# Flamingo block: gated cross-attention followed by a gated feed-forward network

A Trainium2 kernel in raw Bass, and a series of changes to it. Each change is traced through the code, then its result is given.

The kernel projects context and tokens to keys, values and queries, runs masked attention, adds the gated result to `X`, and then applies a gated feed-forward network whose weights are formed on chip. Most fp32 matrix products are split into high and low parts and run as three PE passes, and most projections use a seven-product block scheme in `quad(q)`. SP carries the loads and stores, the PE multiplies and transposes, ACT makes high parts and copies out of PSUM, the Vector engine makes low parts and sums, and Pool prepares further sums. Buffers are placed at fixed offsets and PSUM banks are named by number, so nothing on different engines is ordered except by the written semaphore counts. Each engine walks the same loop of quads, attention pairs and FFN blocks, and waits for counts that the others raise.

## The inputs

The reference program's inputs, by name, type and shape:

~~~text
x: float32 [32, 64, 512]
ctx_4096: float32 [32, 64, 512]
g_xattn: float32 [1]
g_ffn: float32 [1]
L0_xattn_Wq: float32 [4096, 512]
L0_xattn_Wk: float32 [1024, 512]
L0_xattn_Wv: float32 [1024, 512]
L0_xattn_Wd: float32 [512, 4096]
L0_ffn_gate_w: float32 [1792, 512]
L0_ffn_gate_su: float32 [1792, 4]
L0_ffn_gate_sv: float32 [4, 512]
L0_ffn_up_w: float32 [1792, 512]
L0_ffn_up_su: float32 [1792, 4]
L0_ffn_up_sv: float32 [4, 512]
L0_ffn_down_w: float32 [512, 1792]
L0_ffn_down_su: float32 [512, 4]
L0_ffn_down_sv: float32 [4, 1792]
~~~

## The kernel

This version passes the check below. Parts that the changes do not touch are left out, as marked.

~~~python
from contextlib import ExitStack
import concourse.bass as bass
from concourse import mybir
F32 = mybir.dt.float32
F32R = mybir.dt.float32r
ALU = mybir.AluOpType
ACT = mybir.ActivationFunctionType
AX = mybir.AxisListType
P = 128
B, S, D = 32, 64, 512
T = B * S
TT = T // P
KC = D // P
HKV, G, DK = 8, 4, 128
C = 256
NCH = T // C
CB = C // S
CT = C // P
NU = HKV * NCH
HS = S // 2
NR = 2 * G
LR = S + HS
I = 1792
NJ = I // P
NP = 3 * NJ
R = 4
NTB = D // HS
SCALE = float(DK) ** -0.5
MASKED = -3.0e38
EPS = 1e-5
NB = 2
BT = T // (2 * NB)
NHP = HKV * G // 2
NV, NK = NCH, HKV // 2
Q0 = NV + NK
NQ = Q0 + NB * NHP
NW = NQ - NV
NF = NB * NJ
# ... lines 39 to 41 left out
def flamingo(nc, es, x, ctx_t, g_xattn, g_ffn, w1, wq, wd, wf, sf_l, sf_r, out):
    base = 16512
    def at(kib, name, shape, dt=F32):
        return nc.alloc_sbuf_tensor_at(name, shape, dt, offset=base + int(kib * 1024))
    def sem(name):
        return es.enter_context(nc.semaphore(name))
    def f32(ap):
        return ap.bitcast(F32)
    def f32r(ap):
        return ap.bitcast(F32R)
    kd = nc.dram_tensor("k_scratch", [HKV, NCH, P, C], F32).ap()
    vd = nc.dram_tensor("v_scratch", [HKV, NCH, P, CT, DK], F32).ap()
    qd = nc.dram_tensor("q_scratch", [HKV, NCH, P, 2, CB, 2, S], F32).ap()
    ed = nc.dram_tensor("ffn_eff_scratch", [NP, P, D], F32).ap()
    td = nc.dram_tensor("x2_scratch", [TT // 2, 2, NTB, HS, NTB // 4, HS], F32).ap()
# ... lines 57 to 109 left out
    X = at(23, "X", [P, TT, D])
# ... lines 111 to 139 left out
    banks = es.enter_context(nc.psum_tensor("bank", [P, 8, 512], F32))
# ... lines 141 to 151 left out
    d_e, d_eo, d_lr = sem("d_e"), sem("d_eo"), sem("d_lr")
    d_X, d_wd, d_out = sem("d_X"), sem("d_wd"), sem("d_out")
    d_q = [sem(f"d_q{n}") for n in range(2)]
    d_k = [sem(f"d_k{n}") for n in range(2)]
    d_v = [sem(f"d_v{n}") for n in range(2)]
    d_f, d_dn = sem("d_f"), sem("d_dn")
    g_const, g_pow, c_split, v_c0 = sem("g_const"), sem("g_pow"), sem("c_split"), sem("v_c0")
    v_c1 = sem("v_c1")
    g_t, g_s, g_wa, g_wd, g_xn = sem("g_t"), sem("g_s"), sem("g_wa"), sem("g_wd"), sem("g_xn")
    g_t2, g_fs, g_fw, g_dn, g_c22 = sem("g_t2"), sem("g_fs"), sem("g_fw"), sem("g_dn"), sem("g_c22")
    g_ct, g_cl, a_ch, v_ws, a_wvh, v_wvl = (sem("g_ct"), sem("g_cl"), sem("a_ch"), sem("v_ws"), sem("a_wvh"),
                                            sem("v_wvl"))
    p_k, p_xt, p_e = sem("p_k"), sem("p_xt"), sem("p_e")
    p_p = {n: sem(f"p_p{n}") for n in range(1, 8)}
    p_st, p_o, p_y = sem("p_st"), sem("p_o"), sem("p_y")
    p_f = {n: sem(f"p_f{n}") for n in range(1, 8)}
    p_yf = sem("p_yf")
    v_xt2, d_xt2, d_xb2 = sem("v_xt2"), sem("d_xt2"), sem("d_xb2")
    a_c0, a_chi, a_k, a_w1, a_tanh = sem("a_c0"), sem("a_chi"), sem("a_k"), sem("a_w1"), sem("a_tanh")
    a_xn2 = sem("a_xn2")
    a_xt, a_xhi, a_wa, a_s1, a_s5, a_c11 = (sem("a_xt"), sem("a_xhi"), sem("a_wa"), sem("a_s1"), sem("a_s5"),
                                            sem("a_c11"))
    a_lr, a_wd, a_exp, a_o = sem("a_lr"), sem("a_wd"), sem("a_exp"), sem("a_o")
# ... lines 175 to 186 left out
    LOADS = [0, 1, 2, 3, *range(1, NCH)]
    E_GAP = (NV - 1, NV)
    E_AT = {q: m for m, q in enumerate(q for q in range(NQ) if q not in E_GAP)}
    E_MOVE = E_AT[NV + 1]
    STATS = {q: m for m, q in enumerate((0, 3, 5, 7, 11, 15, 19, 23))}
    APPLY, COLUMNS, X_SPLIT = ({q + n: m for q, m in STATS.items()} for n in range(1, 4))
    WD_FIRST = range(NQ - 8, NQ - 4)
    WV_ORDER = (0, 4, 3, 2, 1, 5, 6)
    def c_load(j):
        return j + 3 if j else 0
    def c_buffer(i):
        return c_raw[i % 2] if i else c_first
    def by_block(ap):
        return ap.rearrange("p k (b h s) -> p k h b s", h=2, s=HS)
    def rows_of(ap):
        return ap.rearrange("p k (b s) -> p k b s", s=HS)
    V_BUFFER = (0, 1, 0, 1, 0, 0, 0, 0)
# ... lines 204 to 212 left out
    def result(q, e, half):
        if q < NV:
            return v_st[V_BUFFER[q]][:, 4 * e:4 * e + 4, half, :]
        if q < Q0:
            return kq[q % 2][:, e, :, half * P:(half + 1) * P]
        return q_st[q % 2][:, :, 2 * half:2 * half + 2, e, :]
    def split(q, ap):
        if q < Q0:
            return ap.rearrange("p (n c) -> p n c", n=4)
        return ap.rearrange("p (n c s) -> p n c s", n=4, c=2)
    NWD = NU // 4
# ... lines 224 to 229 left out
    NPAIR = NU // 2
# ... lines 231 to 254 left out
    WD_LATE = {2 * k: (k, (0, 1)) for k in range(2, NWD)}
    WD_EARLY = {2 * k + 1: (k, (0, 1, 2, 3) if k == 1 else (2, 3)) for k in range(1, NWD)}
# ... lines 257 to 260 left out
    F_FIRST = NPAIR - 2
    def d_buffer(n):
        return 0 if n % 2 == 0 else 1 if n < 13 else 2
    def down_bank(n, k):
        return 4 + k % 4 if n < NF - 1 else (0, 1, 3, 4, 2, 5, 6, 7)[k]
    def ffn_tile(n, k):
        return 2 * (4 * (n // NJ) + k % 4) + k // 4
    block = es.enter_context(nc.Block())
    @block.sync
    def _(sp):
        def load_c(i):
            if 3 <= i < 6:
                sp.wait_ge(a_chi, i - 1)
                sp.wait_ge(c_split, i - 2)
            if i >= 6:
                sp.wait_ge(g_cl, 3 * (i - 4))
            sp.dma_start(c_buffer(i)[:, :, :], ctx_t[LOADS[i]]).then_inc(d_c[i % 2], 16)
        def store_k(c):
            for n in range(4):
                sp.wait_ge(a_k, 4 * c + n + 1)
                sp.dma_start(kd[:, c].rearrange("h p t -> p h t")[:, 2 * n:2 * n + 2, :],
                             k_st[:, 2 * n:2 * n + 2, :]).then_inc(d_ko[n], 16)
        def load_w1(part):
            i, j = W1_PARTS[part]
            to = wk_raw[:, i:j, :] if i < HKV else wv_raw[:, i - HKV:j - HKV, :]
            sp.dma_start(to, w1[i:j].rearrange("n p d -> p n d")).then_inc(d_w1[part], 16)
        def load_x(m):
            if m:
                sp.wait_ge(p_xt, 2 * m)
            sp.dma_start(x_st[:, :, :], x[2 * m:2 * m + 2].rearrange("n p d -> p n d")).then_inc(d_x, 16)
        def load_w(w):
            if w < 2:
                sp.wait_ge(v_wvl, 7)
                sp.wait_ge(d_vo[1], 16 * 2)
            elif w < 4:
                sp.wait_ge(p_p[3], NV)
            else:
                sp.wait_ge(g_wa, 3 * (w - 1))
            if w < NK:
                raw = w1[2 * w:2 * w + 2].rearrange("e p d -> p e d")
            else:
                g, ep = wq_pair(w)
                raw = wq[g][:, ep * 2 * D:(ep + 1) * 2 * D].rearrange("p (e d) -> p e d", e=2)
            sp.dma_start(w_raw[w_buffer(w)][:, :, :], raw).then_inc(d_wq[w % 2], 16)
        def load_lr(m):
            if m:
                sp.wait_ge(v_lr, 2 * m)
            if m == E_MOVE:
                sp.wait_ge(v_e, m)
            sp.dma_start(el_raw[m >= E_MOVE][:, :], sf_l[m]).then_inc(d_lr, 16)
            sp.dma_start(er_raw[m >= E_MOVE][:, :], sf_r[m]).then_inc(d_lr, 16)
        def load_e(m):
            if m:
                sp.wait_ge(v_e, m)
            if m == E_MOVE:
                sp.wait_ge(p_p[3], NV)
            sp.dma_start(e_raw[m >= E_MOVE][:, :], wf[m]).then_inc(d_e, 16)
        def store_e(m):
            sp.wait_ge(v_e, m + 1)
            sp.dma_start(ed[m], e_eff[:, :]).then_inc(d_eo, 16)
        def store_q(q):
            sp.wait_ge(a_c11, q + 1)
            sp.wait_ge(v_c22, q + 1)
            sp.wait_ge(v_c21, q + 1)
            sp.wait_ge(v_c12, q + 1)
            if q < NV:
                sp.dma_start(vd[:, q].rearrange("h p t d -> p h (t d)"),
                             v_st[V_BUFFER[q]][:, :, :, :].rearrange("p h t d -> p h (t d)")).then_inc(d_vo[V_BUFFER[q]], 16)
                return
            w = q - NV
            if w < NK:
                for e in range(2):
                    sp.dma_start(kd[2 * w + e, NCH // 2:].rearrange("a p t -> p a t"),
                                 kq[q % 2][:, e, :, :]).then_inc(d_kq[w % 2], 16)
                return
            b, (g, ep) = block_of(q), wq_pair(w)
            sp.dma_start(qd[g, 4 * b:4 * b + 4, :, ep].rearrange("a p c e s -> p a (c e s)"),
                         q_st[q % 2][:, :, :, :, :].rearrange("p a c e s -> p a (c e s)")).then_inc(d_qo[w % 2], 16)
        def load_wd(k):
            if k:
                sp.wait_ge(g_wd, 4 * k)
            sp.dma_start(wd_raw[:, :, :], wd[k % HKV].rearrange("p (e d) -> p e d", e=G)).then_inc(d_wd, 16)
        def load_X(n):
            sp.dma_start(X[:, 4 * n:4 * n + 4, :], x[4 * n:4 * n + 4].rearrange("n p d -> p n d")).then_inc(d_X, 16)
# ... lines 345 to 353 left out
            sp.dma_start(k_sb[u % 2][:, :], kd[g, c]).then_inc(d_k[u % 2], 16)
        def load_v(u):
            g, c = second(u)
            if u >= 2:
                sp.wait_ge(p_o, u - 1)
            sp.dma_start(v_sb[u % 2][:, :, :], vd[g, c]).then_inc(d_v[u % 2], 16)
        sp.dma_start(c_first[:, :2, :], ctx_t[0][:, :2, :]).then_inc(d_c0, 16)
        load_w1(0)
        sp.dma_start(c_first[:, 2:, :], ctx_t[0][:, 2:, :]).then_inc(d_c1, 16)
        for part in range(1, 5):
            load_w1(part)
        load_c(1)
        for part in range(5, len(W1_PARTS)):
            load_w1(part)
# ... lines 368 to 379 left out
        store_k(3)
        def quad_dmas(q):
            w = q - NV
            m = E_AT[q] if q in E_AT else 0
            if q:
                store_q(q - 1)
            if m:
                store_e(m - 1)
                load_e(m)
            if q + 6 < len(LOADS):
                load_c(q + 6)
            if q in E_AT and m + 1 < NP:
                load_lr(m + 1)
            if q in (NV - 4, NV - 3):
                load_w(q - NV + 4)
            if w == 0:
                load_w(2)
            if 0 <= w and w + 3 < NW:
                load_w(w + 3)
# ... lines 399 to 449 left out
        def load_down(n):
            if n:
                sp.wait_ge(g_dn, n)
            sp.dma_start(dn_raw[:, :], ed[3 * (n % NJ) + 2]).then_inc(d_dn, 16)
        for p in range(3, NPAIR):
# ... lines 455 to 466 left out
            if p == NPAIR - 4:
                sp.wait_ge(d_eo, 16 * NP)
                for n in range(2):
                    sp.wait_ge(d_qo[n], 16 * NB * NHP // 2)
# ... lines 471 to 477 left out
        for n in range(1, NF):
# ... lines 479 to 481 left out
            if n - 1 in TURN2:
                turn_columns(TURN2[n - 1])
            if n == NJ + 2:
                sp.wait_ge(v_yf, 8 * NJ)
                sp.dma_start(out[:TT // 2].rearrange("n p d -> p n d"), X[:, :TT // 2, :]).then_inc(d_out, 16)
        load_down(NF - 1)
        for k in range(8):
            sp.wait_ge(v_yf, 8 * (NF - 1) - 3 + k + 1)
            t = ffn_tile(NF - 1, k)
            sp.dma_start(out[t], X[:, t, :]).then_inc(d_out, 16)
        sp.wait_ge(d_out, 16 * 9)
    @block.tensor
    def _(pe):
        def three_pass(to, pairs, start=True, stop=True, onto=False):
            n = 0
            for (ah, al), (bh, bl) in pairs:
                for a, b in ((ah, bh), (ah, bl), (al, bh)):
                    last = pe.matmul(to, a, b, start=(start and n == 0), stop=(stop and n == 3 * len(pairs) - 1),
                                     skip_group_check=onto)
                    n += 1
            return last
        def keys(c):
            p = c % 2
            if c:
                pe.wait_ge(a_chi, c + 1)
                pe.wait_ge(c_split, c)
            for h in range(HKV):
                to = bank[h // 2][:, (h % 2) * C:(h % 2 + 1) * C]
                if c == 0:
                    pe.wait_ge(v_wk, h + 1)
                if h % 2 == 0 and c:
                    pe.wait_ge(a_k, 4 * c + h // 2 - 3)
                pairs = [((wk_hi[:, h, k, :], wk_lo[:, h, k, :]), (c_hi[p][:, k, :], c_lo[p][:, k, :]))
                         for k in range(KC)]
                if c == 0 and h == 0:
                    pe.wait_ge(v_c0, 1)
                    three_pass(to, pairs[:2], stop=False)
                    pe.wait_ge(v_c1, 1)
                    last = three_pass(to, pairs[2:], start=False)
                else:
                    last = three_pass(to, pairs)
                if h % 2:
                    last.then_inc(p_k, 1)
        def columns(m):
            for p in range(2):
# ... lines 527 to 529 left out
                for k in range(KC):
                    last = pe.transpose(f32r(bank[4 + p][:, k * P:(k + 1) * P]), x_cols[:, p, k * P:(k + 1) * P],
                                        ident_r[:, :])
                last.then_inc(p_xt, 1)
        def effective(m):
            pe.wait_ge(v_lr, 2 * (m + 1))
            pe.wait_ge(a_lr, 2 * (m + 1))
            if m:
                pe.wait_ge(v_e, m)
            pe.matmul(bank[7][:, :], el[:96, :], er[:96, :], start=True, stop=True).then_inc(p_e, 1)
        pe.wait_ge(v_ident, 1)
        for c in range(NCH // 2):
            keys(c)
        def product(q, n, to, a, b, onto=False):
            w, s = q - NV, q % 4
            if q < NV:
                pairs = [((cc[:, s, 0, b, k, :], cc[:, s, 1, b, k, :]), (wv_hi[:, a, k, :], wv_lo[:, a, k, :]))
                         for k in range(2)]
                out = bank[to][:, :]
            else:
# ... lines 550 to 552 left out
                out = bank[to][:, :].rearrange("p (s t) -> p s t", s=4)
            three_pass(out, pairs, start=not onto, onto=onto).then_inc(p_p[n], 1)
        def quad(q):
            if q == 0:
                pe.wait_ge(v_wvl, 7)
                pe.wait_ge(a_k, 4 * NCH // 2 - 3)
            else:
                pe.wait_ge(a_c11, q)
            if q < NV:
                pe.wait_ge(a_ch, 3 * (q + 1))
                pe.wait_ge(g_cl, 3 * (q + 1))
            else:
                pe.wait_ge(a_wa, 3 * (q - NV + 1))
                pe.wait_ge(g_wa, 3 * (q - NV + 1))
            if q >= Q0:
                pe.wait_ge(a_xhi, 4 * (block_of(q) + 1))
                pe.wait_ge(v_xlo, 4 * (block_of(q) + 1))
            product(q, 1, 0, 0, 0)
            if q:
                pe.wait_ge(v_t2, q)
            else:
                pe.wait_ge(a_k, 4 * NCH // 2 - 2)
            product(q, 6, 1, 4, 4)
            if q:
                pe.wait_ge(v_c12, q)
            else:
                pe.wait_ge(a_k, 4 * NCH // 2 - 1)
            product(q, 5, 2, 3, 3)
            if q in COLUMNS:
                columns(COLUMNS[q])
            if q:
                pe.wait_ge(v_c21, q)
            else:
                pe.wait_ge(a_k, 4 * NCH // 2)
            product(q, 4, 3, 2, 6)
            pe.wait_ge(a_s1, q + 1)
            product(q, 2, 0, 1, 1, onto=True)
            pe.wait_ge(v_t1, q + 1)
            product(q, 7, 1, 5, 5, onto=True)
            if q in E_AT:
                effective(E_AT[q])
            pe.wait_ge(a_s5, q + 1)
            product(q, 3, 2, 6, 2, onto=True)
# ... lines 596 to 695 left out
        def ffn_product(n, number, to, a, b, onto=False):
            blk = n // NJ
            lo = x2_lo_last[:, :, 0] if blk == 1 and b == 6 else x2_lo[blk][:, :, b]
            three_pass(bank[to][:, :].rearrange("p (s t) -> p s t", s=4),
                       [((wf_hi[:, a, k, :], wf_lo[:, a, k, :]), (x2_hi[blk][:, :, b, k, :], lo[:, :, k, :]))
                        for k in range(2)], start=not onto, onto=onto).then_inc(p_f[number], 1)
        def gate_up(n):
            if n % NJ == 0:
# ... lines 704 to 731 left out
        def down(n):
# ... lines 733 to 735 left out
            for k in range(8):
# ... lines 737 to 739 left out
                if n == NF - 1:
# ... lines 741 to 744 left out
                    elif k == 3:
                        pe.wait_ge(v_yf, 8 * n - 3)
                    elif k >= 5:
                        pe.wait_ge(a_yf, k - 4)
                elif 8 * n + k >= 4:
                    pe.wait_ge(v_yf, 8 * n + k - 3)
                else:
                    pe.wait_ge(v_y, 2 * (NU - 2) + k + 1)
                to = bank[down_bank(n, k)][:, :]
                pe.matmul(to, d_hi[b][:, half, cols], dn_hi[n == NF - 1][:, :], start=True, stop=False)
                pe.matmul(to, d_hi[b][:, half, cols], dn_lo[n == NF - 1][:, :], start=False, stop=False)
                pe.matmul(to, d_lo[b][:, half, cols], dn_hi[n == NF - 1][:, :], start=False, stop=True).then_inc(p_yf, 1)
        gate_up(0)
        for i in range(2 * NU - 4, 2 * NU):
            output(i)
        gate_up(1)
# ... lines 761 to 766 left out
    def _(a):
        def chi(c):
            a.wait_ge(d_c[c % 2], 16 * ((c + 1) // 2))
            if c >= 2:
                a.wait_ge(p_k, 4 * (c - 1))
            a.activation(c_hi[c % 2][:, :, :], c_buffer(c)[:, :, :], ACT.Copy).then_inc(a_chi, 1)
        def wv_hi_of(n):
            k = WV_ORDER[n]
            if k < 3:
                part = {0: 0, 1: 2, 2: 6}[k]
                a.wait_ge(d_w1[5 + part // 2], 16)
                raw = wv_raw[:, part:part + 2, :]
            else:
# ... lines 780 to 782 left out
        def keys_out(c):
            for n in range(4):
                a.wait_ge(p_k, 4 * c + n + 1)
                if c:
                    a.wait_ge(d_ko[n], 16 * c)
                a.activation(k_st[:, 2 * n:2 * n + 2, :], bank[n][:, :].rearrange("p (h t) -> p h t", h=2),
                             ACT.Copy).then_inc(a_k, 1)
                if 1 <= c <= 2 and 4 * (c - 1) + n < 7:
                    wv_hi_of(4 * (c - 1) + n)
        def c_combinations(j):
            s, raw = j % 4, by_block(c_buffer(c_load(j))[:, :, :])
            if j == 0:
                a.wait_ge(d_c0, 16)
                a.wait_ge(d_c1, 16)
            else:
                a.wait_ge(d_c[c_load(j) % 2], 16 * ((c_load(j) + 1) // 2))
            a.wait_ge(g_ct, 4 * (j + 1))
            if 1 <= j <= 3:
                a.wait_ge(p_k, 4 * NCH // 2)
                if j == 3:
                    for n in range(4):
                        a.wait_ge(d_ko[n], 16 * NCH // 2)
            if j >= 4:
                a.wait_ge(p_p[3], j - 3)
            a.activation(rows_of(cc[:, s, 0, 0:2, :, :].rearrange("p n k t -> p (n k) t")), raw[:, :, 0],
                         ACT.Copy).then_inc(a_ch, 1)
            a.activation(rows_of(cc[:, s, 0, 2, :, :]), raw[:, 2:, 1], ACT.Copy).then_inc(a_ch, 1)
            a.activation(cc[:, s, 0, 3:7, :, :], ct[:, :, :, :], ACT.Copy).then_inc(a_ch, 1)
        def apply1(m):
            a.wait_ge(g_nm, m + 1)
            for p in range(2):
                a.activation(x_st[:, p, :], x_st[:, p, :], ACT.Identity, bias=shift[:, p:p + 1],
                             scale=rstd[:, p:p + 1]).then_inc(a_xn, 1)
        def x_columns(m):
            a.wait_ge(p_xt, 2 * m + 1)
            if m:
                a.wait_ge(v_xlo, m)
            a.activation(xb[:, 1:3, :, :], bank[4][:, :].rearrange("p (n k t) -> p n k t", n=2, k=2),
                         ACT.Copy).then_inc(a_xt, 1)
            a.wait_ge(p_xt, 2 * m + 2)
            a.activation(xb[:, 0:4:3, :, :], bank[5][:, :].rearrange("p (n k t) -> p n k t", n=2, k=2),
                         ACT.Copy).then_inc(a_xt, 1)
        def x_hi(m):
            a.wait_ge(g_t, 4 * (m + 1))
            if m < 2:
                a.wait_ge(v_wvl, 7)
                a.wait_ge(p_k, 4 * NCH // 2)
                a.wait_ge(g_cl, 3)
            else:
                a.wait_ge(p_p[3], NV if m < 4 else Q0)
            a.activation(xc[m // 4][:, m % 4, 0, :, :, :], xb[:, 1:8, :, :], ACT.Copy).then_inc(a_xhi, 1)
        def left_hi(w):
            p, raw, sums = w % 2, w_raw[w_buffer(w)], ws[w_buffer(w)]
            a.wait_ge(d_wq[p], 16 * (w // 2 + 1))
            if w == 0:
                a.wait_ge(g_cl, 3 * NCH)
            elif w == 1:
                a.wait_ge(p_p[3], NV)
            else:
                a.wait_ge(p_p[3], NV + w - 1)
            a.activation(wa_hi[p][:, 0:2, :, :].rearrange("p n k d -> p (n k d)"), raw[:, 0, :],
                         ACT.Copy).then_inc(a_wa, 1)
            a.activation(wa_hi[p][:, 2, :, :].rearrange("p k d -> p (k d)"), raw[:, 1, D // 2:],
                         ACT.Copy).then_inc(a_wa, 1)
            a.wait_ge(g_s, 4 * (w + 1))
            a.activation(wa_hi[p][:, 3:7, :, :], sums[:, :, :, :], ACT.Copy).then_inc(a_wa, 1)
        def lr_hi(m):
            a.wait_ge(d_lr, 32 * (m + 1))
            if m:
                a.wait_ge(p_e, m)
            a.activation(el[:, :], el_raw[m >= E_MOVE][:, :], ACT.Copy).then_inc(a_lr, 1)
            a.activation(er[:, :], er_raw[m >= E_MOVE][:, :], ACT.Copy).then_inc(a_lr, 1)
        def quad(q):
            w = q - NV
            if -1 <= w < NW - 1 and q < NQ - 1:
                left_hi(w + 1)
            a.wait_ge(p_p[1], q + 1)
            if q:
                a.wait_ge(v_t2, q)
            a.activation(s1[:, :], bank[0][:, :], ACT.Copy).then_inc(a_s1, 1)
            if q == 0:
                lr_hi(0)
            a.wait_ge(p_p[5], q + 1)
            if q:
                a.wait_ge(v_c22, q)
            a.activation(s5[:, :], bank[2][:, :], ACT.Copy).then_inc(a_s5, 1)
            if q in X_SPLIT:
                x_hi(X_SPLIT[q])
            if q in COLUMNS:
                x_columns(COLUMNS[q])
            a.wait_ge(p_p[2], q + 1)
            if 2 <= q < NV:
                a.wait_ge(d_vo[V_BUFFER[q]], 16 * v_stored(q))
            if q == NV:
                a.wait_ge(d_vo[0], 16 * V_BUFFER.count(0))
            if 2 <= w < NK + 2:
                a.wait_ge(d_kq[w % 2], 32 * (w // 2))
            if w >= NK + 2:
                a.wait_ge(d_qo[w % 2], 16 * ((w - NK) // 2))
            a.activation(result(q, 0, 0), split(q, bank[0][:, :]), ACT.Copy).then_inc(a_c11, 1)
            if q + 2 < NCH:
                c_combinations(q + 2)
            if q + 1 in E_AT:
                lr_hi(E_AT[q + 1])
            if q in APPLY:
                apply1(APPLY[q])
            if q == NQ - 2:
                exponentials(0)
        def output_hi(k, e):
            if e == 0:
# ... lines 893 to 895 left out
                if k == 1:
                    a.wait_ge(p_p[3], NQ)
                    a.wait_ge(v_e, NP)
            a.activation(wd_hi[k % 2][:, e, :], wd_raw[:, e, :], ACT.Copy).then_inc(a_wd, 1)
        def exponentials(p):
            a.wait_ge(g_sub, 2 * p + 2)
            a.activation(prob_of(p)[:, :, :], prob_of(p)[:, :, :], ACT.Exp, scale=SCALE).then_inc(a_exp, 1)
        def out_hi(u):
            a.wait_ge(p_o, u // 2 * 2 + 2)
            if u % 2:
                a.wait_ge(v_o, 2 * u)
            if u >= 2:
                a.wait_ge(p_y, 2 * u - 2)
            for n in range(2):
                a.activation(o_hi[u % 2][:, :, n * P:(n + 1) * P].rearrange("p e (b s) -> p b e s", b=2),
                             banks[:, value_bank(u) + 2 * n:value_bank(u) + 2 * n + 2, value_columns(u)].rearrange(
                                 "p b (e s) -> p b e s", e=G), ACT.Copy).then_inc(a_o, 1)
# ... lines 913 to 919 left out
        def x2_hi_of(m):
# ... lines 921 to 927 left out
            if m == 7:
                a.wait_ge(p_yf, 8 * 12)
            a.activation(x2_hi[blk][:, s].rearrange("p n k t -> p (n k) t"),
                         xb2[:, 1:8, :, :].rearrange("p n k t -> p (n k) t"), ACT.Copy).then_inc(a_x2hi, 1)
# ... lines 932 to 948 left out
        def down_hi(n):
            a.wait_ge(d_dn, 16 * (n + 1))
            if 0 < n < NF - 1:
                a.wait_ge(p_yf, 8 * n)
            a.activation(dn_hi[n == NF - 1][:, :], dn_raw[:, :], ACT.Copy).then_inc(a_dn, 1)
        def d_hi_of(n, half):
            a.wait_ge(v_m, 2 * n + half + 1)
            if n >= 2:
                a.wait_ge(p_yf, 8 * (n - 1))
            if n == 13:
                a.wait_ge(v_x2lo, 12)
            a.activation(d_hi[d_buffer(n)][:, half, :], bank[2 * half][:, :], ACT.Copy).then_inc(a_d, 1)
        def scaled(k):
            n = NF - 2
            a.wait_ge(p_yf, 8 * n + k + 1)
            if k == 5:
                a.wait_ge(v_m, 2 * NF - 1)
# ... lines 966 to 970 left out
            a.activation((f1, ft1, ft2)[k - 5][:, :], bank[down_bank(n, k)][:, :], ACT.Copy,
                         scale=tg[:, 1:2]).then_inc(a_yf, 1)
        def ffn(n):
            a.wait_ge(p_f[1], n + 1)
# ... lines 975 to 997 left out
            if n == NF - 1:
                scaled(7)
            if n in SUMS2:
                x2_hi_of(SUMS2[n])
            if n < NF - 1:
                down_hi(n)
        a.wait_ge(d_c0, 16)
        a.activation(c_hi[0][:, :2, :], c_first[:, :2, :], ACT.Copy).then_inc(a_c0, 1)
        for n in range(HKV):
            if n == 1:
                a.wait_ge(d_c1, 16)
                a.activation(c_hi[0][:, 2:, :], c_first[:, 2:, :], ACT.Copy).then_inc(a_chi, 1)
            a.wait_ge(d_w1[n // 2 + 1 if n else 0], 16)
            a.activation(wk_hi[:, n, :, :].rearrange("p k d -> p (k d)"), wk_raw[:, n, :], ACT.Copy).then_inc(a_w1, 1)
        chi(1)
        keys_out(0)
        chi(2)
        c_combinations(0)
        a.wait_ge(d_g, 32)
        a.activation(tg[:, :], graw[:, :], ACT.Tanh).then_inc(a_tanh, 1)
        keys_out(1)
        chi(3)
# ... lines 1020 to 1050 left out
                for part in range(3):
                    gate_up_hi(0, part)
        for u in range(NU - 4, NU):
            out_hi(u)
        for n in range(NF):
            ffn(n)
    @block.vector
    def _(v):
        def c0_lo(half):
            part = slice(2 * half, 2 * half + 2)
            v.wait_ge(a_chi if half else a_c0, 1)
            v.tensor_tensor(c_lo[0][:, part, :], c_first[:, part, :], f32(c_hi[0][:, part, :]),
                            ALU.subtract).then_inc(v_c1 if half else v_c0, 1)
        def wv_sums():
            for part in range(5, 9):
                v.wait_ge(d_w1[part], 16)
            v.wait_ge(a_w1, HKV)
            v.wait_ge(v_wk, HKV)
            a11, a12, a21, a22 = (wv_raw[:, 2 * n:2 * n + 2, :] for n in range(4))
            v.tensor_tensor(wvs[:, 0], a21, a22, ALU.add).then_inc(v_ws, 1)
            v.tensor_tensor(wvs[:, 2], a11, a21, ALU.subtract).then_inc(v_ws, 1)
            v.wait_ge(v_ws, 1)
# ... lines 1073 to 1084 left out
        def ln_moments(n):
            v.wait_ge(v_bn, 2 * n + 2)
            if 1 <= n <= 12:
                v.wait_ge(g_nm, n)
            for p in range(2):
                v.bn_aggr(moments[:, p, :], bn[:, p, :]).then_inc(v_ln, 1)
            v.wait_ge(v_ln, 2 * n + 2)
            v.tensor_scalar(veps[:, :], moments[:, :, 1], EPS, None, ALU.add).then_inc(v_eps, 1)
            if n < 12:
                v.tensor_scalar(neg_mean[:, :], moments[:, :, 0], -1.0, None, ALU.mult).then_inc(v_nm, 1)
        def stats1(m):
            v.wait_ge(d_x, 16 * (m + 1))
            ln_bn(lambda p: x_st[:, p, :])
        def x_lo(m):
            v.wait_ge(a_xhi, m + 1)
            to = xc[m // 4][:, m % 4]
            v.tensor_tensor(to[:, 1], xb[:, 1:8, :, :], f32(to[:, 0]), ALU.subtract).then_inc(v_xlo, 1)
        def lr_lo(m):
            v.wait_ge(a_lr, 2 * (m + 1))
            n = m >= E_MOVE
            for to, raw, part in ((el, el_raw[n], slice(64, 96)), (er, er_raw[n], slice(32, 64))):
                v.tensor_tensor(to[part, :], raw[part, :], f32(to[part, :]), ALU.subtract).then_inc(v_lr, 1)
        def effective(m):
            v.wait_ge(p_e, m + 1)
            v.wait_ge(d_e, 16 * (m + 1))
            if m:
                v.wait_ge(d_eo, 16 * m)
            v.tensor_tensor(e_eff[:, :], bank[7][:, :], e_raw[m >= E_MOVE][:, :], ALU.mult).then_inc(v_e, 1)
        def quad(q):
            w = q - NV
            if q:
                v.wait_ge(v_c12, q)
            v.wait_ge(p_p[6], q + 1)
            v.wait_ge(a_s1, q + 1)
            v.tensor_tensor(t1[:, :], bank[1][:, :], s1[:, :], ALU.add).then_inc(v_t1, 1)
            if q == 0:
                lr_lo(0)
            if q in APPLY:
                if q - 1 not in X_SPLIT:
                    stats1(APPLY[q])
                ln_moments(APPLY[q])
            if q - 1 in X_SPLIT:
                x_lo(X_SPLIT[q - 1])
            if q == NQ - 2:
                maxima(0)
            if q == NQ - 1:
                inverse(0)
                maxima(1)
                probs_turned(0)
            v.wait_ge(p_p[7], q + 1)
            if q:
                v.wait_ge(v_c21, q)
            v.tensor_tensor(t2[:, :], bank[1][:, :], s1[:, :], ALU.add).then_inc(v_t2, 1)
            if q >= NQ - 2:
                effective(E_AT[q])
            v.wait_ge(v_t2, q + 1)
            v.wait_ge(a_s5, q + 1)
            if 2 <= q < NV:
                v.wait_ge(d_vo[V_BUFFER[q]], 16 * v_stored(q))
            if q == NV:
                v.wait_ge(d_vo[0], 16 * V_BUFFER.count(0))
            if 2 <= w < NK + 2:
                v.wait_ge(d_kq[w % 2], 32 * (w // 2))
            if w >= NK + 2:
                v.wait_ge(d_qo[w % 2], 16 * ((w - NK) // 2))
            v.tensor_tensor(result(q, 1, 1), split(q, t2[:, :]), split(q, s5[:, :]), ALU.add).then_inc(v_c22, 1)
            v.wait_ge(p_p[4], q + 1)
            v.tensor_tensor(result(q, 1, 0), split(q, t2[:, :]), split(q, bank[3][:, :]),
                            ALU.subtract).then_inc(v_c21, 1)
            v.wait_ge(p_p[3], q + 1)
            v.tensor_tensor(result(q, 0, 1), split(q, bank[2][:, :]), split(q, t1[:, :]), ALU.add).then_inc(v_c12, 1)
            if q in E_AT and q < NQ - 2:
                effective(E_AT[q])
            if q + 1 in E_AT:
                lr_lo(E_AT[q + 1])
            if q in STATS and q in X_SPLIT:
                stats1(STATS[q])
            if q == NQ - 2:
                sums(0)
        def turned(u):
            v.wait_ge(p_st, u + 1)
            v.transpose(prob_of(u // 2)[:, u % 2 * G:(u % 2 + 1) * G, :].rearrange("p n k -> p (n k)"),
                        bank[score_bank(u)][:, :G * LR]).then_inc(v_turn, 1)
# ... lines 1168 to 1173 left out
        def sums(p):
            v.wait_ge(a_exp, p + 1)
            for n, keys in enumerate((slice(0, HS), slice(HS, LR))):
                v.tensor_reduce(row_sum[:, :, n], prob_of(p)[:, :, keys], AX.X, ALU.add).then_inc(v_sum, 1)
        def inverse(p):
            v.wait_ge(v_sum, 2 * p + 2)
# ... lines 1180 to 1182 left out
        def probs_turned(p):
            v.wait_ge(g_p, 2 * p + 2)
            if p == 2:
                v.wait_ge(g_wa, 3 * NW)
            if p >= 4:
                v.wait_ge(p_o, 2 * p - 2)
            v.transpose(pt_of(p)[:, :, :].rearrange("p n k -> p (n k)"),
                        prob_of(p)[:, :, :].rearrange("p n k -> p (n k)")).then_inc(v_pt, 1)
        def out_lo(u):
            if u >= 2:
                v.wait_ge(p_y, 2 * u - 2)
            if u == 3:
                v.wait_ge(d_eo, 16 * NP)
            for n in range(2):
                v.wait_ge(a_o, 2 * u + n + 1)
# ... lines 1198 to 1201 left out
        def add_to_x(i):
# ... lines 1203 to 1208 left out
            to = X[:, CT * second(u)[1] + t, :]
            v.scalar_tensor_tensor(to, bank[output_bank(i)][:, :], tg[:, 0:1], to, ALU.mult, ALU.add).then_inc(v_y, 1)
        def stats2(m):
            v.wait_ge(v_y, 2 * last_unit(m) + 2)
            if m:
                if m <= 4:
                    v.wait_ge(a_xn2, 2 * m)
                else:
                    v.wait_ge(g_xn, 2 * (m - 4))
            ln_bn(lambda p: X[:, 2 * m + p, :])
# ... lines 1219 to 1227 left out
        def x2_sums(m):
# ... lines 1229 to 1235 left out
            v.tensor_tensor(xb2[:, 7], xb2[:, 5], xb2[:, 2], ALU.subtract).then_inc(v_x2s, 1)
        def x2_lo_of(m, last=False):
            blk, s = m // 4, m % 4
            v.wait_ge(a_x2hi, m + 1)
            for to, part in ([(x2_lo[0], slice(0, 7))] if blk == 0 else
                             [(x2_lo_last, slice(6, 7))] if last else [(x2_lo[1], slice(0, 6))]):
                v.tensor_tensor(to[:, s].rearrange("p n k t -> p (n k) t"),
                                xb2[:, 1 + part.start:1 + part.stop, :, :].rearrange("p n k t -> p (n k) t"),
                                f32(x2_hi[blk][:, s, part]).rearrange("p n k t -> p (n k) t"),
                                ALU.subtract).then_inc(v_x2lo, 1)
        def ffn_sums(n):
            v.wait_ge(p_f[6], n + 1)
            v.wait_ge(a_f1, n + 1)
            if n:
                v.wait_ge(v_f12, n)
            v.tensor_tensor(ft1[:, :], bank[1][:, :], f1[:, :], ALU.add).then_inc(v_f1, 1)
        def gated(n):
            v.wait_ge(p_f[7], n + 1)
            if n:
                v.wait_ge(g_c22, n)
            v.tensor_tensor(ft2[:, :], bank[1][:, :], f1[:, :], ALU.add).then_inc(v_f2, 1)
            v.wait_ge(v_f2, n + 1)
            v.tensor_tensor(f1[:, :], ft2[:, :], bank[3][:, :], ALU.subtract).then_inc(v_f21, 1)
            v.wait_ge(v_f21, n + 1)
            v.wait_ge(a_silu, 2 * n + 1)
            v.tensor_tensor(bank[0][:, :], bank[0][:, :], f1[:, :], ALU.mult).then_inc(v_m, 1)
            if n:
                add_ffn(n - 1, (0,))
            v.wait_ge(p_f[3], n + 1)
            v.tensor_tensor(bank[2][:, :], bank[2][:, :], ft1[:, :], ALU.add).then_inc(v_f12, 1)
        def d_lo_of(n, half):
            v.wait_ge(a_d, 2 * n + half + 1)
            if n >= 2:
                v.wait_ge(p_yf, 8 * (n - 1))
            v.tensor_tensor(d_lo[d_buffer(n)][:, half, :], bank[2 * half][:, :], f32(d_hi[d_buffer(n)][:, half, :]),
                            ALU.subtract).then_inc(v_d, 1)
        def gated_second(n):
            v.wait_ge(a_silu, 2 * n + 2)
            v.wait_ge(g_c22, n + 1)
            v.tensor_tensor(bank[2][:, :], bank[2][:, :], f5[:, :], ALU.mult).then_inc(v_m, 1)
        def add_ffn(n, tiles):
            for k in tiles:
                v.wait_ge(p_yf, 8 * n + k + 1)
                if n == NF - 1 and k >= 5:
                    v.wait_ge(g_yf, k - 4)
                to = X[:, ffn_tile(n, k), :]
                v.scalar_tensor_tensor(to, bank[down_bank(n, k)][:, :], tg[:, 1:2], to, ALU.mult, ALU.add).then_inc(v_yf, 1)
        v.wait_ge(g_const, 6)
        v.tensor_copy(ident_r[:, :], ident[:, :]).then_inc(v_ident, 1)
        for n in range(4):
            rows = slice(n * HS, (n + 1) * HS)
            v.tensor_copy(mask[rows, :], mask4[rows, n, :]).then_inc(v_const, 1)
        c0_lo(0)
        for n in range(HKV):
            if n == 1:
                c0_lo(1)
            v.wait_ge(a_w1, n + 1)
            v.tensor_tensor(wk_lo[:, n, :, :].rearrange("p k d -> p (k d)"), wk_raw[:, n, :],
                            f32(wk_hi[:, n, :, :]).rearrange("p k d -> p (k d)"), ALU.subtract).then_inc(v_wk, 1)
        wv_sums()
        for n in range(7):
            wv_lo_of(n)
# ... lines 1298 to 1374 left out
                for i in range(2 * NU - 4, 2 * NU):
                    add_to_x(i)
            if n in SUMS2:
                x2_lo_of(SUMS2[n])
            if n in ROWS2 and n not in SUMS2:
                stats2(ROWS2[n])
        add_ffn(NF - 1, range(8))
    @block.gpsimd
    def _(g):
        g.memset(ident[:, :], 0.0).then_inc(g_const, 1)
        g.memset(mask4[:, :, :], 0.0).then_inc(g_const, 1)
        g.memset(neg_half[:, :], -0.5).then_inc(g_const, 1)
        g.wait_ge(g_const, 3)
        g.affine_select(out=ident[:, :], in_=ident[:, :], compare_op=ALU.not_equal, fill=1.0, base=0,
                        pattern=[[-1, P]], channel_multiplier=1).then_inc(g_const, 1)
        g.affine_select(out=mask4[:, :, :], in_=mask4[:, :, :], compare_op=ALU.is_ge, fill=MASKED, base=0,
                        pattern=[[-HS, 4], [-1, HS]], channel_multiplier=1).then_inc(g_const, 2)
        def c_lo_of(c):
            g.wait_ge(a_chi, c + 1)
            if c >= 2:
                g.wait_ge(p_k, 4 * (c - 1))
            g.tensor_tensor(c_lo[c % 2][:, :, :], c_buffer(c)[:, :, :], f32(c_hi[c % 2][:, :, :]),
                            ALU.subtract).then_inc(c_split, 1)
        def c_sums(j):
            raw, to = by_block(c_buffer(c_load(j))[:, :, :]), [rows_of(ct[:, n]) for n in range(4)]
            if j == 0:
                g.wait_ge(d_c0, 16)
                g.wait_ge(d_c1, 16)
            else:
                g.wait_ge(d_c[c_load(j) % 2], 16 * ((c_load(j) + 1) // 2))
                g.wait_ge(a_ch, 3 * j)
                g.wait_ge(g_cl, 3 * j)
            b11, b12, b21, b22 = raw[:, :2, 0], raw[:, :2, 1], raw[:, 2:, 0], raw[:, 2:, 1]
            g.tensor_tensor(to[0], b12, b11, ALU.subtract).then_inc(g_ct, 1)
# ... lines 1409 to 1424 left out
        def ln_pow(n):
# ... lines 1426 to 1431 left out
            if n < 12:
                g.wait_ge(g_pow, n + 1)
                g.wait_ge(v_nm, n + 1)
                g.tensor_tensor(shift[:, :], neg_mean[:, :], rstd[:, :], ALU.mult).then_inc(g_nm, 1)
        def x_sums(m):
            g.wait_ge(a_xt, 2 * m + 2)
# ... lines 1438 to 1443 left out
        def left_sums(w):
# ... lines 1445 to 1448 left out
            if w == 1:
                g.wait_ge(v_lr, 2 * E_MOVE)
            if w == 2:
                g.wait_ge(p_p[3], NV)
# ... lines 1453 to 1507 left out
        def ffn_left_sums(n):
# ... lines 1509 to 1514 left out
            to = [fs[:, k, :, :].rearrange("p k d -> p (k d)") for k in range(4)]
            g.tensor_tensor(to[0], a21, a22, ALU.add).then_inc(g_fs, 1)
            g.tensor_tensor(to[2], a11, a21, ALU.subtract).then_inc(g_fs, 1)
            g.wait_ge(g_fs, 4 * n + 1)
# ... lines 1519 to 1532 left out
        def second_up(n):
            g.wait_ge(v_f2, n + 1)
            g.wait_ge(a_f5, n + 1)
            g.tensor_tensor(f5[:, :], ft2[:, :], f5[:, :], ALU.add).then_inc(g_c22, 1)
        def ffn(n):
            if n + 1 < NF:
# ... lines 1539 to 1552 left out
            if n < NF - 1:
                down_lo(n)
        def add_scaled(k):
            to = X[:, ffn_tile(NF - 2, k), :]
            g.wait_ge(a_yf, k - 4)
            g.tensor_tensor(to, to, (f1, ft1, ft2)[k - 5][:, :], ALU.add).then_inc(g_yf, 1)
        c_sums(0)
        c_lo_of(1)
        c_lo_of(2)
        c_combinations_lo(0)
        c_lo_of(3)
        c_sums(1)
        c_combinations_lo(1)
        for q in range(NQ):
# ... lines 1567 to 1623 left out
def kernel(**inputs):
# ... lines 1625 to 1654 left out
    args = [nc.dram_tensor(f"in_{k}", v.shape, F32, kind="ExternalInput").ap() for k, v in arrays.items()]
    out = nc.dram_tensor("out", [TT, P, D], F32, kind="ExternalOutput").ap()
# ... lines 1657 to 1660 left out
~~~

## The check

Each version is built for the chip and then run in the instruction-level simulator with its race detector on. The run must end, and the outputs must be finite and agree with the reference within bounds. A version can fail by a data race (a PSUM bank conflict among them), a semaphore race, a deadlock, NaN or inf, wrong values, a read of memory that it has not written, or a refusal by the build. The simulator fills memory that was never written with NaN and refuses most reads of bytes that still belong to an earlier tile.

## Change 1, to the kernel above

~~~diff
--- before.py
+++ after.py
@@ -165,7 +165,7 @@
     p_p = {n: sem(f"p_p{n}") for n in range(1, 8)}
     p_st, p_o, p_y = sem("p_st"), sem("p_o"), sem("p_y")
     p_f = {n: sem(f"p_f{n}") for n in range(1, 8)}
-    p_yf = sem("p_yf")
+    p_yf, p_half, v_half = sem("p_yf"), sem("p_half"), sem("v_half")
     v_xt2, d_xt2, d_xb2 = sem("v_xt2"), sem("d_xt2"), sem("d_xb2")
     a_c0, a_chi, a_k, a_w1, a_tanh = sem("a_c0"), sem("a_chi"), sem("a_k"), sem("a_w1"), sem("a_tanh")
     a_xn2 = sem("a_xn2")
@@ -265,6 +265,10 @@
         return 4 + k % 4 if n < NF - 1 else (0, 1, 3, 4, 2, 5, 6, 7)[k]
     def ffn_tile(n, k):
         return 2 * (4 * (n // NJ) + k % 4) + k // 4
+    def store_last(engine, k):
+        t = ffn_tile(NF - 1, k)
+        engine.wait_ge(v_yf, 8 * (NF - 1) - 3 + k + 1)
+        engine.dma_start(out[t], X[:, t, :]).then_inc(d_out, 16)
     block = es.enter_context(nc.Block())
     @block.sync
     def _(sp):
@@ -485,11 +489,12 @@
                 sp.wait_ge(v_yf, 8 * NJ)
                 sp.dma_start(out[:TT // 2].rearrange("n p d -> p n d"), X[:, :TT // 2, :]).then_inc(d_out, 16)
         load_down(NF - 1)
-        for k in range(8):
-            sp.wait_ge(v_yf, 8 * (NF - 1) - 3 + k + 1)
-            t = ffn_tile(NF - 1, k)
-            sp.dma_start(out[t], X[:, t, :]).then_inc(d_out, 16)
-        sp.wait_ge(d_out, 16 * 9)
+        for k in range(0, 8, 2):
+            store_last(sp, k)
+        t = ffn_tile(NF - 1, 7)
+        sp.wait_ge(v_half, 1)
+        sp.dma_start(out[t][:, :D // 2], X[:, t, :D // 2]).then_inc(d_out, 16)
+        sp.wait_ge(d_out, 16 * 10)
     @block.tensor
     def _(pe):
         def three_pass(to, pairs, start=True, stop=True, onto=False):
@@ -751,6 +756,13 @@
                 else:
                     pe.wait_ge(v_y, 2 * (NU - 2) + k + 1)
                 to = bank[down_bank(n, k)][:, :]
+                if n == NF - 1 and k == 7:
+                    for part, done, to in ((slice(0, D // 2), p_half, bank[7]), (slice(D // 2, D), p_yf, bank[0])):
+                        if done is p_yf:
+                            pe.wait_ge(v_yf, 8 * n - 3 + 1)
+                        three_pass(to[:, part], [((d_hi[b][:, half, cols], d_lo[b][:, half, cols]),
+                                                  (dn_hi[1][:, part], dn_lo[1][:, part]))]).then_inc(done, 1)
+                    continue
                 pe.matmul(to, d_hi[b][:, half, cols], dn_hi[n == NF - 1][:, :], start=True, stop=False)
                 pe.matmul(to, d_hi[b][:, half, cols], dn_lo[n == NF - 1][:, :], start=False, stop=False)
                 pe.matmul(to, d_lo[b][:, half, cols], dn_hi[n == NF - 1][:, :], start=False, stop=True).then_inc(p_yf, 1)
@@ -1054,6 +1066,11 @@
             out_hi(u)
         for n in range(NF):
             ffn(n)
+        for k in range(1, 7, 2):
+            store_last(a, k)
+        t = ffn_tile(NF - 1, 7)
+        a.wait_ge(v_yf, 8 * NF - 3)
+        a.dma_start(out[t][:, D // 2:], X[:, t, D // 2:]).then_inc(d_out, 16)
     @block.vector
     def _(v):
         def c0_lo(half):
@@ -1378,7 +1395,14 @@
                 x2_lo_of(SUMS2[n])
             if n in ROWS2 and n not in SUMS2:
                 stats2(ROWS2[n])
-        add_ffn(NF - 1, range(8))
+        add_ffn(NF - 1, range(7))
+        t = ffn_tile(NF - 1, 7)
+        v.wait_ge(g_yf, 3)
+        for part, done, added, last in ((slice(0, D // 2), p_half, v_half, bank[7]),
+                                        (slice(D // 2, D), p_yf, v_yf, bank[0])):
+            v.wait_ge(done, 1 if done is p_half else 8 * NF)
+            v.scalar_tensor_tensor(X[:, t, part], last[:, part], tg[:, 1:2], X[:, t, part],
+                                   ALU.mult, ALU.add).then_inc(added, 1)
     @block.gpsimd
     def _(g):
         g.memset(ident[:, :], 0.0).then_inc(g_const, 1)
~~~

The change computes the last FFN tile's down product in two column halves, in `bank[7]` and `bank[0]`, adds each half separately, and divides the final stores between the SP and ACT queues. Two things are to be checked: whether `bank[0]` is rewritten only after its earlier product has been added to `X`, and whether the counts awaited on `v_yf`, `v_half` and `d_out` cover every final add and store.

With `NF = 28` the last block has `n = 27`, and `down_bank(27, 0)` is 0. Its first product lands in `bank[0]`, and `add_ffn(NF - 1, range(7))` reads it for `k = 0`. Three tiles of block 26 go through `add_scaled`, so `v_yf` stands at 8 * 27 - 3 = 213 before that add and at 214 after it. The PE waits `v_yf, 8 * n - 3 + 1`, which is 214, before the second half enters `bank[0]`. The first half enters `bank[7]` after `a_yf >= 3`, which `scaled(7)` raises once it has read that bank. The Vector engine reads it behind `p_half >= 1` while the PE writes another bank.

Seven whole tiles bring `v_yf` to 220, and the second half's add makes 221, the `8 * NF - 3` that ACT awaits. `v_half >= 1` covers the other half. `p_yf` ends at 224, equal to `8 * NF`. On `d_out` there are one early store, five from SP and four from ACT, so ten increments of 16 meet `16 * 10`.

Verdict: it passes the check.

Result: the version passed the check.

## Change 2, to the kernel above

~~~diff
--- before.py
+++ after.py
@@ -383,12 +383,14 @@
             m = E_AT[q] if q in E_AT else 0
             if q:
                 store_q(q - 1)
+            if q in E_AT and m + 1 < NP and m + 1 != E_MOVE:
+                load_lr(m + 1)
             if m:
                 store_e(m - 1)
                 load_e(m)
             if q + 6 < len(LOADS):
                 load_c(q + 6)
-            if q in E_AT and m + 1 < NP:
+            if q in E_AT and m + 1 == E_MOVE:
                 load_lr(m + 1)
             if q in (NV - 4, NV - 3):
                 load_w(q - NV + 4)
@@ -1120,8 +1122,7 @@
             if q == 0:
                 lr_lo(0)
             if q in APPLY:
-                if q - 1 not in X_SPLIT:
-                    stats1(APPLY[q])
+                stats1(APPLY[q])
                 ln_moments(APPLY[q])
             if q - 1 in X_SPLIT:
                 x_lo(X_SPLIT[q - 1])
@@ -1157,8 +1158,6 @@
                 effective(E_AT[q])
             if q + 1 in E_AT:
                 lr_lo(E_AT[q + 1])
-            if q in STATS and q in X_SPLIT:
-                stats1(STATS[q])
             if q == NQ - 2:
                 sums(0)
         def turned(u):
~~~

The change issues `load_lr(m + 1)` ahead of `store_e` and `load_e`, except for block `E_MOVE`, and always runs `stats1` just before `ln_moments`. Two things are to be checked: whether the `v_lr` count that the earlier `load_lr` awaits can be reached without a DMA queued behind it, and whether `stats1` at its later place still reads `x_st` before `apply1` overwrites it.

For `E_AT[q] = m`, `load_lr(m + 1)` waits `v_lr >= 2 * (m + 1)`. The last two increments come from `lr_lo(m)` at the end of DVE `quad(q - 1)`, or behind `t1` in `quad(0)` for `m = 0`. It needs `lr_hi(m)`, which needs `d_lr` from `load_lr(m)`, issued earlier. The DMAs now queued behind are `store_e(m - 1)`, `load_e(m)` and `load_c(q + 6)`. The first two serve `effective(m)` in DVE `quad(q)`, and the third serves `c_combinations(q + 3)` in ACT `quad(q + 1)`, so `lr_lo(m)` needs none of them. Block `E_MOVE = 7` also waits `v_e >= 7`, raised by `effective(6)` after `load_e(6)`; its call at `q = 6` stays behind that load.

Only `q = 4` lies in `APPLY` with `q - 1` in `X_SPLIT`, so just `stats1(1)` moves, from the end of DVE `quad(3)` into `quad(4)`. `ln_moments(1)` follows it, waits `v_bn >= 4`, and then raises `v_nm` to 2. `ln_pow(1)` waits for that 2 before the `g_nm` that `apply1(1)` awaits, so `x_st` is read before it is overwritten.

Verdict: it passes the check.

Result: the version passed the check.

## Change 3, on top of change 2

~~~diff
--- before.py
+++ after.py
@@ -383,15 +383,13 @@
             m = E_AT[q] if q in E_AT else 0
             if q:
                 store_q(q - 1)
-            if q in E_AT and m + 1 < NP and m + 1 != E_MOVE:
+            if q in E_AT and m + 1 < NP:
                 load_lr(m + 1)
             if m:
                 store_e(m - 1)
                 load_e(m)
             if q + 6 < len(LOADS):
                 load_c(q + 6)
-            if q in E_AT and m + 1 == E_MOVE:
-                load_lr(m + 1)
             if q in (NV - 4, NV - 3):
                 load_w(q - NV + 4)
             if w == 0:
@@ -856,12 +854,16 @@
             a.activation(er[:, :], er_raw[m >= E_MOVE][:, :], ACT.Copy).then_inc(a_lr, 1)
         def quad(q):
             w = q - NV
-            if -1 <= w < NW - 1 and q < NQ - 1:
+            copy_first = q in COLUMNS and w >= 0
+            copied_first = copy_first and q - 1 in X_SPLIT
+            if -1 <= w < NW - 1 and q < NQ - 1 and not copy_first:
                 left_hi(w + 1)
             a.wait_ge(p_p[1], q + 1)
             if q:
                 a.wait_ge(v_t2, q)
             a.activation(s1[:, :], bank[0][:, :], ACT.Copy).then_inc(a_s1, 1)
+            if copy_first:
+                left_hi(w + 1)
             if q == 0:
                 lr_hi(0)
             a.wait_ge(p_p[5], q + 1)
@@ -870,7 +872,7 @@
             a.activation(s5[:, :], bank[2][:, :], ACT.Copy).then_inc(a_s5, 1)
             if q in X_SPLIT:
                 x_hi(X_SPLIT[q])
-            if q in COLUMNS:
+            if q in COLUMNS and not copied_first:
                 x_columns(COLUMNS[q])
             a.wait_ge(p_p[2], q + 1)
             if 2 <= q < NV:
@@ -882,6 +884,8 @@
             if w >= NK + 2:
                 a.wait_ge(d_qo[w % 2], 16 * ((w - NK) // 2))
             a.activation(result(q, 0, 0), split(q, bank[0][:, :]), ACT.Copy).then_inc(a_c11, 1)
+            if copied_first:
+                x_columns(COLUMNS[q])
             if q + 2 < NCH:
                 c_combinations(q + 2)
             if q + 1 in E_AT:
~~~

The change issues every `load_lr(m + 1)` before `store_e` and `load_e`, and on ACT moves some `left_hi` calls behind the `s1` copy and some `x_columns` calls behind the `a_c11` copy. Two things are to be checked: whether the moved `x_columns` rewrites `xb` only after `x_lo` has read it, and whether the `v_e` count awaited by `load_lr(E_MOVE)` is reachable without the `load_e` queued behind it.

`copied_first` asks for `q` in `COLUMNS`, `w >= 0` and `q - 1` in `X_SPLIT`; only `q = 9` meets all three, with block 3. There `x_columns(3)` waits `v_xlo >= 3`, and the third increment is `x_lo(2)`, which reads `xb`. It stands in DVE `quad(9)` behind `t1`, so `xb` is rewritten only after that read.

`E_GAP` takes 7 and 8 out of `E_AT`, so `E_AT[6]` is 6 and `E_MOVE = E_AT[NV + 1]` is 7. In `quad_dmas(6)` SP now reaches `load_lr(7)` ahead of `load_e(6)`. Its wait `v_lr >= 14` is met by `lr_lo(6)` at the end of DVE `quad(5)`. Then comes `v_e >= 7`, while `effective(0)` to `effective(5)` have given 6.

The seventh increment is `effective(6)` at the end of DVE `quad(6)`. It waits `d_e >= 16 * (m + 1)`, which is 112. Loads 0 to 5 give 96, and the missing 16 belong to `load_e(6)`, which SP has queued behind its own wait. SP waits for the Vector engine and the Vector engine waits for SP.

Verdict: it deadlocks.

Result: the version deadlocked.

~~~text
DeadlockException: Deadlock detected!
simulate(): machine quiescent with 38 timeline(s) still parked — deadlock:
  core 0 I-10627: parked on SemWait { wait: SyncWait { sync_type: semaphore, id: 219, ant_name: Some("v_xlo"), wait_mode: sem_ge_imm, wait_value: Some(2), wait_reg: None }, receive_overhead_ns: 8 }
  core 0 I-10629: parked on DeviceAcquire { device: Engine { engine: Activation, component: WAIT_STAGE }, role: OTHER, parts: DeviceParts { mask: 65535, mode: 0 } }
  core 0 I-10631: parked on DeviceAcquire { device: Engine { engine: Activation, component: WAIT_STAGE }, role: OTHER, parts: DeviceParts { mask: 65535, mode: 0 } }
  core 0 I-12840: parked on SemWait { wait: SyncWait { sync_type: semaphore, id: 130, ant_name: Some("d_e"), wait_mode: sem_ge_imm, wait_value: Some(112), wait_reg: None }, receive_overhead_ns: 11 }
[cut]
~~~

## Change 4, on top of change 2

~~~diff
--- before.py
+++ after.py
@@ -856,12 +856,16 @@
             a.activation(er[:, :], er_raw[m >= E_MOVE][:, :], ACT.Copy).then_inc(a_lr, 1)
         def quad(q):
             w = q - NV
-            if -1 <= w < NW - 1 and q < NQ - 1:
+            copy_first = q in COLUMNS and w >= 0
+            copied_first = copy_first and q - 1 in X_SPLIT
+            if -1 <= w < NW - 1 and q < NQ - 1 and not copy_first:
                 left_hi(w + 1)
             a.wait_ge(p_p[1], q + 1)
             if q:
                 a.wait_ge(v_t2, q)
             a.activation(s1[:, :], bank[0][:, :], ACT.Copy).then_inc(a_s1, 1)
+            if copy_first:
+                left_hi(w + 1)
             if q == 0:
                 lr_hi(0)
             a.wait_ge(p_p[5], q + 1)
@@ -870,7 +874,7 @@
             a.activation(s5[:, :], bank[2][:, :], ACT.Copy).then_inc(a_s5, 1)
             if q in X_SPLIT:
                 x_hi(X_SPLIT[q])
-            if q in COLUMNS:
+            if q in COLUMNS and not copied_first:
                 x_columns(COLUMNS[q])
             a.wait_ge(p_p[2], q + 1)
             if 2 <= q < NV:
@@ -882,6 +886,8 @@
             if w >= NK + 2:
                 a.wait_ge(d_qo[w % 2], 16 * ((w - NK) // 2))
             a.activation(result(q, 0, 0), split(q, bank[0][:, :]), ACT.Copy).then_inc(a_c11, 1)
+            if q in COLUMNS and q - 1 in X_SPLIT:
+                x_columns(COLUMNS[q])
             if q + 2 < NCH:
                 c_combinations(q + 2)
             if q + 1 in E_AT:
~~~

The change moves some `left_hi` calls on ACT behind the `s1` copy, and adds an `x_columns` call behind the `a_c11` copy under its own condition. Two things are to be checked: whether each `q` in `COLUMNS` runs `x_columns` exactly once, so that `a_xt` keeps its count, and whether a delayed `left_hi` still completes without a wait that depends on later ACT work.

`COLUMNS` has the keys 2, 5, 7, 9, 13, 17, 21 and 25, and `X_SPLIT` contains 6 and 8. For a key of `COLUMNS` the first call is skipped only under `copied_first`, which demands `w >= 0`; the added call demands only `q - 1 in X_SPLIT`. At `q = 7`, `w` is -1 and 6 is in `X_SPLIT`, so `x_columns(2)` runs twice.

The first run lifts `a_xt` to 6, which releases Pool's `x_sums(2)` to form from `xb` the sums that `x_hi(2)` later copies. The second run's waits, `p_xt >= 5`, `v_xlo >= 2` and `p_xt >= 6`, were all met by the first. It rewrites `xb[:, 1:3, :, :]` with no wait for `g_t >= 12`, so this write and Pool's reads are unordered. The repeat also carries `a_xt` to 8, the gate of `x_sums(3)`, but that block comes afterwards.

At the second place, the delayed `left_hi(w + 1)` waits `p_p[3] >= NV + w`, the last product of the quad before. The `s1` copy ahead of it needs `a_wa` no further than `left_hi(w)` raises it. That move is harmless; the doubled call is a data race on `xb`.

Verdict: it fails with a data race.

Result: the version failed with a data race.

~~~text
RaceCondition: Single-core race (core 0)
WRITE(xb_67) without proper synchronization with prior op READ(xb_67) which is Pool instruction #95, but this WRITE is only synchronized with Pool instructions through #87.
Prior Instruction I-16257 :  PL TensorTensor wait:S[a_xt]>=6 out=[dt.float32@xb_67_set+1024:[[2048, 128], [1, 256]]] in=[dt.float32@xb_67_set:[[2048, 128], [1, 256]], dt.float32@xb_67_set+256:[[2048, 128], [1, 256]]] op=AluOpType.subtract  update:S[g_t]++1
Current Instruction I-10635 : ACT Activation wait:S[v_xlo]>=2 out=[dt.float32@xb_67_set+256:[[2048, 128], [1, 512]]] in=[dt.float32@bank_set+2048:[[4096, 128], [1, 512]], 0, 1, 0] func=ActivationFunctionType.Copy  update:S[a_xt]++1
~~~

## Change 5, on top of change 2

~~~diff
--- before.py
+++ after.py
@@ -383,15 +383,13 @@
             m = E_AT[q] if q in E_AT else 0
             if q:
                 store_q(q - 1)
-            if q in E_AT and m + 1 < NP and m + 1 != E_MOVE:
+            if q in E_AT and m + 1 < NP:
                 load_lr(m + 1)
             if m:
                 store_e(m - 1)
                 load_e(m)
             if q + 6 < len(LOADS):
                 load_c(q + 6)
-            if q in E_AT and m + 1 == E_MOVE:
-                load_lr(m + 1)
             if q in (NV - 4, NV - 3):
                 load_w(q - NV + 4)
             if w == 0:
@@ -856,12 +854,15 @@
             a.activation(er[:, :], er_raw[m >= E_MOVE][:, :], ACT.Copy).then_inc(a_lr, 1)
         def quad(q):
             w = q - NV
-            if -1 <= w < NW - 1 and q < NQ - 1:
+            copy_first = q in COLUMNS and w >= 0
+            if -1 <= w < NW - 1 and q < NQ - 1 and not copy_first:
                 left_hi(w + 1)
             a.wait_ge(p_p[1], q + 1)
             if q:
                 a.wait_ge(v_t2, q)
             a.activation(s1[:, :], bank[0][:, :], ACT.Copy).then_inc(a_s1, 1)
+            if copy_first:
+                left_hi(w + 1)
             if q == 0:
                 lr_hi(0)
             a.wait_ge(p_p[5], q + 1)
@@ -870,7 +871,7 @@
             a.activation(s5[:, :], bank[2][:, :], ACT.Copy).then_inc(a_s5, 1)
             if q in X_SPLIT:
                 x_hi(X_SPLIT[q])
-            if q in COLUMNS:
+            if q in COLUMNS and q - 1 not in X_SPLIT:
                 x_columns(COLUMNS[q])
             a.wait_ge(p_p[2], q + 1)
             if 2 <= q < NV:
@@ -882,6 +883,8 @@
             if w >= NK + 2:
                 a.wait_ge(d_qo[w % 2], 16 * ((w - NK) // 2))
             a.activation(result(q, 0, 0), split(q, bank[0][:, :]), ACT.Copy).then_inc(a_c11, 1)
+            if q in COLUMNS and q - 1 in X_SPLIT:
+                x_columns(COLUMNS[q])
             if q + 2 < NCH:
                 c_combinations(q + 2)
             if q + 1 in E_AT:
~~~

The change issues every `load_lr(m + 1)` before `store_e` and `load_e`, delays some `left_hi` calls, and runs `x_columns` behind the `a_c11` copy wherever `q - 1` is in `X_SPLIT`. Two things are to be checked: whether the `v_e` count that `load_lr(E_MOVE)` awaits can be reached before SP issues the following `load_e`, and whether each `q` in `COLUMNS` runs `x_columns` exactly once.

With 7 and 8 in `E_GAP`, `E_AT[6]` is 6 and `E_MOVE` is 7. `quad_dmas(6)` therefore runs `store_q(5)`, `load_lr(7)`, `store_e(5)` and `load_e(6)`, in that order. `load_lr(7)` carries two waits. `v_lr >= 14` is supplied by `lr_lo(6)`, which closes DVE `quad(5)`. `v_e >= 7` needs seven calls of `effective`, and those through DVE `quad(5)` are six.

The seventh, `effective(6)`, closes DVE `quad(6)` and first waits `d_e >= 16 * 7`, which is 112. Each `load_e` adds 16, so `load_e(0)` to `load_e(5)` leave 96. The last 16 come from `load_e(6)`, which SP issues only after `v_e` has reached 7. `v_e` stays at 6, `d_e` stays at 96, and the circle of SP and Vector engine is closed.

For the second place, the guards `q - 1 not in X_SPLIT` and `q - 1 in X_SPLIT` exclude each other. The keys 7 and 9 take the late call and 2, 5, 13, 17, 21 and 25 the early one. Each runs `x_columns` once, so the deadlock comes from the load order alone.

Verdict: it deadlocks.

Result: the version deadlocked.

~~~text
DeadlockException: Deadlock detected!
simulate(): machine quiescent with 37 timeline(s) still parked — deadlock:
  core 0 I-10627: parked on SemWait { wait: SyncWait { sync_type: semaphore, id: 122, ant_name: Some("d_vo0"), wait_mode: sem_ge_imm, wait_value: Some(80), wait_reg: None }, receive_overhead_ns: 8 }
  core 0 I-10629: parked on DeviceAcquire { device: Engine { engine: Activation, component: WAIT_STAGE }, role: OTHER, parts: DeviceParts { mask: 65535, mode: 0 } }
  core 0 I-12840: parked on SemWait { wait: SyncWait { sync_type: semaphore, id: 130, ant_name: Some("d_e"), wait_mode: sem_ge_imm, wait_value: Some(112), wait_reg: None }, receive_overhead_ns: 11 }
[cut]
~~~

## Change 6, on top of change 2

~~~diff
--- before.py
+++ after.py
@@ -856,12 +856,16 @@
             a.activation(er[:, :], er_raw[m >= E_MOVE][:, :], ACT.Copy).then_inc(a_lr, 1)
         def quad(q):
             w = q - NV
-            if -1 <= w < NW - 1 and q < NQ - 1:
+            copy_first = q in COLUMNS and w >= 0
+            copied_first = copy_first and q - 1 in X_SPLIT
+            if -1 <= w < NW - 1 and q < NQ - 1 and not copy_first:
                 left_hi(w + 1)
             a.wait_ge(p_p[1], q + 1)
             if q:
                 a.wait_ge(v_t2, q)
             a.activation(s1[:, :], bank[0][:, :], ACT.Copy).then_inc(a_s1, 1)
+            if copy_first:
+                left_hi(w + 1)
             if q == 0:
                 lr_hi(0)
             a.wait_ge(p_p[5], q + 1)
@@ -870,7 +874,7 @@
             a.activation(s5[:, :], bank[2][:, :], ACT.Copy).then_inc(a_s5, 1)
             if q in X_SPLIT:
                 x_hi(X_SPLIT[q])
-            if q in COLUMNS:
+            if q in COLUMNS and not copied_first:
                 x_columns(COLUMNS[q])
             a.wait_ge(p_p[2], q + 1)
             if 2 <= q < NV:
@@ -882,6 +886,8 @@
             if w >= NK + 2:
                 a.wait_ge(d_qo[w % 2], 16 * ((w - NK) // 2))
             a.activation(result(q, 0, 0), split(q, bank[0][:, :]), ACT.Copy).then_inc(a_c11, 1)
+            if copied_first:
+                x_columns(COLUMNS[q])
             if q + 2 < NCH:
                 c_combinations(q + 2)
             if q + 1 in E_AT:
~~~

The change moves `left_hi` behind the `s1` copy on ACT for `q` in `COLUMNS` with `w >= 0`, and `x_columns` behind the `a_c11` copy where `copied_first` holds. Two things are to be checked: whether `x_columns` runs exactly once for each `q` in `COLUMNS`, and whether the waits in the moved calls can be satisfied without later ACT work or PE products that depend on it.

`COLUMNS` holds 2, 5, 7, 9, 13, 17, 21 and 25. `copied_first` is true only at `q = 9`, where `w` is 1 and 8 is in `X_SPLIT`. The guards `not copied_first` and `copied_first` are complementary, so each key runs `x_columns` once and `a_xt` rises by 2 per block.

`x_columns(3)` waits `v_xlo >= 3`, from `x_lo(2)` behind `t1` in DVE `quad(9)`, and `p_xt >= 8`, from `columns(3)`, which the PE issues ahead of product 4. The `a_c11` copy now in front waits `p_p[2] >= 10`. Product 2 follows `v_c21 >= 9` and `a_s1 >= 10`, and `x_columns(3)` raises neither. `x_hi(3)`, which needs the new columns, stands in ACT `quad(10)`.

The moved `left_hi(w + 1)` waits on `d_wq`, `p_p[3] >= q` and `g_s`; the version it starts from meets all three before the `s1` copy. That copy needs product 1, for which the PE awaits `a_wa >= 3 * (w + 1)`, raised by `left_hi(w)`. The PE first awaits the delayed copies in `quad(q + 1)`, and product 1 of `quad(q)` awaits `g_wa` only as far as `3 * (w + 1)`, so no circle forms.

Verdict: it passes the check.

Result: the version passed the check.
